# Moving the routed-output residual add in the last pass over the tiles from GpSimd to the Vector engine, with the gather pacing on GpSimd adjusted

A Trainium2 kernel in raw Bass, reviewed for correctness before it was run.

## The reference

~~~python
import numpy as np
import jax
import jax.numpy as jnp
def _softmax(x, axis=-1):
    return jax.nn.softmax(x, axis=axis)
def _gelu(x):
    return jax.nn.gelu(x, approximate=True)
def _silu(x):
    return jax.nn.silu(x)
def _sigmoid(x):
    return jax.nn.sigmoid(x)
def _layernorm(x, axis=-1, eps=1e-05):
    m = jnp.mean(x, axis=axis, keepdims=True)
    v = jnp.var(x, axis=axis, keepdims=True)
    return (x - m) / jnp.sqrt(v + eps)
def _scatter_add(tgt, idx, src, axis=0):
    return tgt.at[idx].add(src)
def _segment_sum(src, seg, n):
    return jax.ops.segment_sum(src, seg, n)
kernel_name = 'mk_flamingo_gated_d2_seqx_r8_c8ef26'
def setup_inputs(seed: int=0):
    np.random.seed(seed)
    _w = jnp.asarray
    def _rec_inputs():
        import jax
        import jax.numpy as jnp
        _rk = jax.random.key(seed)
        x = -0.0002928 + 1 * jax.random.normal(jax.random.fold_in(_rk, 1), (64, 64, 128), jnp.float32)
        _lenS = 64 - jax.random.randint(jax.random.fold_in(_rk, 7), (64,), 0, max(1, 64 // 4) + 1, jnp.int32)
        _lenS2 = 64 - jax.random.randint(jax.random.fold_in(_rk, 8), (64,), 0, max(1, 64 // 4) + 1, jnp.int32)
        _ctx_2048P = jax.random.normal(jax.random.fold_in(_rk, 11), (64, 16, 256), jnp.float32)
        _ctx_2048c = jax.random.dirichlet(jax.random.fold_in(_rk, 511), 0.3 * jnp.ones((16,), jnp.float32), (64, 64))
        _ctx_2048t = jnp.einsum('bsk,bkd->bsd', _ctx_2048c, _ctx_2048P)
        _ctx_2048t = _ctx_2048t * jax.lax.rsqrt(jnp.mean(jnp.square(_ctx_2048t)) + 1e-12) * 0.953939
        ctx_2048 = -0.000514642 + 1.00011 * (_ctx_2048t + 0.3 * jax.random.normal(jax.random.fold_in(_rk, 611), (64, 64, 256), jnp.float32))
        _validS = jnp.arange(64)[None, :] < _lenS[:, None]
        _validS2 = jnp.arange(64)[None, :] < _lenS2[:, None]
        _causal = jnp.tril(jnp.ones((64, 64), dtype=bool))
        mask_BxS2_if0 = jnp.where(jnp.ones((64, 64), dtype=bool), 4, 0).astype(jnp.int32)
        _g = jax.random.normal(jax.random.fold_in(_rk, 9001), (2, 2), jnp.float32)
        _g = jnp.sign(_g) * jnp.maximum(jnp.abs(_g), 1.0) + (_g == 0) * 1.0
        g_xattn = _g[0]
        g_ffn = _g[1]
        return (x, ctx_2048, mask_BxS2_if0, g_xattn, g_ffn)
    x, ctx_2048, mask_BxS2_if0, g_xattn, g_ffn = _rec_inputs()
    def _L0_xattn_setup():
        import jax, jax.numpy as jnp
        import numpy as np
        NUM_HEADS = 16
        key = jax.random.key(seed)
        ks = jax.random.split(key, 5)
        dim = 128
        B, N, N_c = (4, 128, 32)
        x = jax.random.normal(ks[0], (B, N, dim), dtype=jnp.float32)
        context = jax.random.normal(ks[1], (B, N_c, 2 * dim), dtype=jnp.float32)
        w_qkv = jax.random.normal(ks[2], (3 * dim, dim), dtype=jnp.float32) * 0.02
        w_proj = jax.random.normal(ks[3], (dim, dim), dtype=jnp.float32) * 0.02
        b_proj = jax.random.normal(ks[4], (dim,), dtype=jnp.float32) * 0.02
        return {'x': x, 'context': context, 'w_qkv': w_qkv, 'w_proj': w_proj, 'b_proj': b_proj}
    _L0_xattn_all = _L0_xattn_setup()
    _L0_xattn_in = {k: v for k, v in _L0_xattn_all.items() if k in ('w_qkv', 'w_proj', 'b_proj')}
    del _L0_xattn_all
    def _L0_ffn_setup():
        import jax, jax.numpy as jnp
        import numpy as np
        H = 128
        I = 256
        E = 8
        B, S = (2, 128)
        def _swiglu(x, wg, wu, wd):
            return jax.nn.silu(x @ wg) * (x @ wu) @ wd
        key = jax.random.key(seed)
        ks = jax.random.split(key, 8)
        sc_h = 1.0 / np.sqrt(H)
        sc_i = 1.0 / np.sqrt(I)
        return {'hidden_states': jax.random.normal(ks[0], (B, S, H), jnp.float32), 'gate_w': jax.random.normal(ks[1], (H, E), jnp.float32) * sc_h, 'sh_gate': jax.random.normal(ks[2], (H, I), jnp.float32) * sc_h, 'sh_up': jax.random.normal(ks[3], (H, I), jnp.float32) * sc_h, 'sh_down': jax.random.normal(ks[4], (I, H), jnp.float32) * sc_i, 'rt_gate': jax.random.normal(ks[5], (E, H, I), jnp.float32) * sc_h, 'rt_up': jax.random.normal(ks[6], (E, H, I), jnp.float32) * sc_h, 'rt_down': jax.random.normal(ks[7], (E, I, H), jnp.float32) * sc_i}
    _L0_ffn_all = _L0_ffn_setup()
    _L0_ffn_in = {k: v for k, v in _L0_ffn_all.items() if k in ('gate_w', 'sh_gate', 'sh_up', 'sh_down', 'rt_gate', 'rt_up', 'rt_down')}
    del _L0_ffn_all
    def _L1_xattn_setup():
        import jax, jax.numpy as jnp
        import numpy as np
        B, L, P = (4, 512, 128)
        D_MODEL = 128
        D_GLOBAL = 256
        HEADDIM = 32
        EPSILON = 0.001
        RMS_EPS = 1e-05
        def rmsnorm(x, g, eps=RMS_EPS):
            var = jnp.mean(jnp.square(x), axis=-1, keepdims=True)
            return x * jax.lax.rsqrt(var + eps) * g
        def _hnet_depool(h, h_patch_full, patch_lens):
            h_patch = h_patch_full[..., :D_MODEL]
            bsz, plen = (h_patch.shape[0], h_patch.shape[1])
            seqlen = h.shape[1]
            logp = jnp.full((bsz, plen), -EPSILON, dtype=jnp.float32)
            bidx = jnp.cumsum(patch_lens, axis=1) - 1
            boundary_mask = jnp.zeros((bsz, seqlen), dtype=jnp.int32)
            boundary_mask = boundary_mask.at[jnp.arange(bsz)[:, None], bidx].set(1)
            dt = (-jnp.log(-jnp.expm1(logp))).astype(h_patch.dtype)
            x = h_patch / dt[..., None]
            n_heads = D_MODEL // HEADDIM
            A = -jnp.ones((n_heads,), dtype=jnp.float32)
            bcoef = jnp.exp(logp).astype(h_patch.dtype)
            x4 = x.reshape(bsz, plen, n_heads, HEADDIM)
            a = jnp.exp(dt[:, :, None] * A[None, None, :])
            u = (dt * bcoef)[:, :, None, None] * x4
            a_b = jnp.broadcast_to(a[..., None], u.shape)
            def comb(lft, rgt):
                aL, uL = lft
                aR, uR = rgt
                return (aL * aR, uL * aR + uR)
            _, s = jax.lax.associative_scan(comb, (a_b, u), axis=1)
            depool = s.reshape(bsz, plen, D_MODEL)
            plug = jnp.clip(jnp.cumsum(boundary_mask, axis=1) - 1, 0, plen - 1)
            depool_out = depool[jnp.arange(bsz)[:, None], plug]
            return depool_out + h
        key = jax.random.key(seed)
        k1, k2, k3, k4 = jax.random.split(key, 4)
        embeds = jax.random.normal(k1, (B, L, D_MODEL), dtype=jnp.float32)
        patch_embeds = jax.random.normal(k2, (B, P, D_GLOBAL), dtype=jnp.float32)
        patch_lens = jnp.full((B, P), L // P, dtype=jnp.int64)
        W_in = jax.random.normal(k3, (D_MODEL, D_MODEL), dtype=jnp.float32) * 0.02
        b_in = jnp.zeros((D_MODEL,), dtype=jnp.float32)
        g_res = jnp.ones((D_MODEL,), dtype=jnp.float32)
        g_init = jnp.ones((D_GLOBAL,), dtype=jnp.float32)
        return {'embeds': embeds, 'patch_embeds': patch_embeds, 'patch_lens': patch_lens, 'W_in': W_in, 'b_in': b_in, 'g_res': g_res, 'g_init': g_init}
    _L1_xattn_all = _L1_xattn_setup()
    _L1_xattn_in = {k: v for k, v in _L1_xattn_all.items() if k in ('W_in', 'b_in', 'g_res', 'g_init')}
    del _L1_xattn_all
    def _L1_ffn_setup():
        import jax, jax.numpy as jnp
        import numpy as np
        TOP_K = 2
        key = jax.random.key(seed)
        ks = jax.random.split(key, 5)
        B, S, H, E = (2, 128, 128, 8)
        return {'hidden_states': jax.random.normal(ks[0], (B, S, H), dtype=jnp.float32), 'router_w': jax.random.normal(ks[1], (E, H), dtype=jnp.float32) * 0.02, 'router_b': jax.random.normal(ks[2], (E,), dtype=jnp.float32) * 0.02, 'expert_w': jax.random.normal(ks[3], (E, H, H), dtype=jnp.float32) * 0.02, 'expert_b': jax.random.normal(ks[4], (E, H), dtype=jnp.float32) * 0.02}
    _L1_ffn_all = _L1_ffn_setup()
    _L1_ffn_in = {k: v for k, v in _L1_ffn_all.items() if k in ('router_w', 'router_b', 'expert_w', 'expert_b')}
    del _L1_ffn_all
    return {'x': x, 'ctx_2048': ctx_2048, 'mask_BxS2_if0': mask_BxS2_if0, 'g_xattn': g_xattn, 'g_ffn': g_ffn, 'L0_xattn_w_qkv': _L0_xattn_in['w_qkv'], 'L0_xattn_w_proj': _L0_xattn_in['w_proj'], 'L0_xattn_b_proj': _L0_xattn_in['b_proj'], 'L0_ffn_gate_w': _L0_ffn_in['gate_w'], 'L0_ffn_sh_gate': _L0_ffn_in['sh_gate'], 'L0_ffn_sh_up': _L0_ffn_in['sh_up'], 'L0_ffn_sh_down': _L0_ffn_in['sh_down'], 'L0_ffn_rt_gate': _L0_ffn_in['rt_gate'], 'L0_ffn_rt_up': _L0_ffn_in['rt_up'], 'L0_ffn_rt_down': _L0_ffn_in['rt_down'], 'L1_xattn_W_in': _L1_xattn_in['W_in'], 'L1_xattn_b_in': _L1_xattn_in['b_in'], 'L1_xattn_g_res': _L1_xattn_in['g_res'], 'L1_xattn_g_init': _L1_xattn_in['g_init'], 'L1_ffn_router_w': _L1_ffn_in['router_w'], 'L1_ffn_router_b': _L1_ffn_in['router_b'], 'L1_ffn_expert_w': _L1_ffn_in['expert_w'], 'L1_ffn_expert_b': _L1_ffn_in['expert_b']}
def reference(x, ctx_2048, mask_BxS2_if0, g_xattn, g_ffn, L0_xattn_w_qkv, L0_xattn_w_proj, L0_xattn_b_proj, L0_ffn_gate_w, L0_ffn_sh_gate, L0_ffn_sh_up, L0_ffn_sh_down, L0_ffn_rt_gate, L0_ffn_rt_up, L0_ffn_rt_down, L1_xattn_W_in, L1_xattn_b_in, L1_xattn_g_res, L1_xattn_g_init, L1_ffn_router_w, L1_ffn_router_b, L1_ffn_expert_w, L1_ffn_expert_b):
    import jax
    import jax.numpy as jnp
    def _L0_xattn_ref(x, context, w_qkv, w_proj, b_proj):
        import jax, jax.numpy as jnp
        import numpy as np
        NUM_HEADS = 16
        B, N, C = x.shape
        H = NUM_HEADS
        D = C // H
        scale = D ** (-0.5)
        qkv = (x @ w_qkv.T).reshape(B, N, 3, H, D).transpose(2, 0, 3, 1, 4)
        q, k, v = (qkv[0], qkv[1], qkv[2])
        N_c = context.shape[1]
        kv = context.reshape(B, N_c, 2, H, D).transpose(2, 0, 3, 1, 4)
        extra_k, extra_v = (kv[0], kv[1])
        k = jnp.concatenate([extra_k, k], axis=2)
        v = jnp.concatenate([extra_v, v], axis=2)
        dtype = q.dtype
        attn = jnp.einsum('bhnd,bhmd->bhnm', q * scale, k).astype(jnp.float32)
        attn = jax.nn.softmax(attn, axis=-1).astype(dtype)
        out = jnp.einsum('bhnm,bhmd->bhnd', attn, v)
        out = out.transpose(0, 2, 1, 3).reshape(B, N, C)
        return out @ w_proj.T + b_proj
    def _L0_ffn_ref(hidden_states, gate_w, sh_gate, sh_up, sh_down, rt_gate, rt_up, rt_down):
        import jax, jax.numpy as jnp
        import numpy as np
        H = 128
        I = 256
        E = 8
        B, S = (2, 128)
        def _swiglu(x, wg, wu, wd):
            return jax.nn.silu(x @ wg) * (x @ wu) @ wd
        b, s, h = hidden_states.shape
        x = hidden_states.reshape(-1, h)
        logits = x @ gate_w
        top_val = jnp.max(logits, axis=-1, keepdims=True)
        top_id = jnp.argmax(logits, axis=-1)
        score = jax.nn.sigmoid(top_val)
        xs = x * score
        g = jnp.einsum('th,ehi->eti', xs, rt_gate)
        u = jnp.einsum('th,ehi->eti', xs, rt_up)
        act = jax.nn.silu(g) * u
        y = jnp.einsum('eti,eih->eth', act, rt_down)
        onehot = jax.nn.one_hot(top_id, E, dtype=x.dtype)
        routed = jnp.einsum('eth,te->th', y, onehot)
        shared = _swiglu(x, sh_gate, sh_up, sh_down)
        return (shared + routed).reshape(b, s, h)
    def _L1_xattn_ref(embeds, patch_embeds, patch_lens, W_in, b_in, g_res, g_init):
        import jax, jax.numpy as jnp
        import numpy as np
        B, L, P = (4, 512, 128)
        D_MODEL = 128
        D_GLOBAL = 256
        HEADDIM = 32
        EPSILON = 0.001
        RMS_EPS = 1e-05
        def rmsnorm(x, g, eps=RMS_EPS):
            var = jnp.mean(jnp.square(x), axis=-1, keepdims=True)
            return x * jax.lax.rsqrt(var + eps) * g
        def _hnet_depool(h, h_patch_full, patch_lens):
            h_patch = h_patch_full[..., :D_MODEL]
            bsz, plen = (h_patch.shape[0], h_patch.shape[1])
            seqlen = h.shape[1]
            logp = jnp.full((bsz, plen), -EPSILON, dtype=jnp.float32)
            bidx = jnp.cumsum(patch_lens, axis=1) - 1
            boundary_mask = jnp.zeros((bsz, seqlen), dtype=jnp.int32)
            boundary_mask = boundary_mask.at[jnp.arange(bsz)[:, None], bidx].set(1)
            dt = (-jnp.log(-jnp.expm1(logp))).astype(h_patch.dtype)
            x = h_patch / dt[..., None]
            n_heads = D_MODEL // HEADDIM
            A = -jnp.ones((n_heads,), dtype=jnp.float32)
            bcoef = jnp.exp(logp).astype(h_patch.dtype)
            x4 = x.reshape(bsz, plen, n_heads, HEADDIM)
            a = jnp.exp(dt[:, :, None] * A[None, None, :])
            u = (dt * bcoef)[:, :, None, None] * x4
            a_b = jnp.broadcast_to(a[..., None], u.shape)
            def comb(lft, rgt):
                aL, uL = lft
                aR, uR = rgt
                return (aL * aR, uL * aR + uR)
            _, s = jax.lax.associative_scan(comb, (a_b, u), axis=1)
            depool = s.reshape(bsz, plen, D_MODEL)
            plug = jnp.clip(jnp.cumsum(boundary_mask, axis=1) - 1, 0, plen - 1)
            depool_out = depool[jnp.arange(bsz)[:, None], plug]
            return depool_out + h
        h = rmsnorm(embeds, g_res)
        h = jnp.einsum('bld,ed->ble', h, W_in) + b_in
        h_patch = rmsnorm(patch_embeds, g_init)
        return _hnet_depool(h, h_patch, patch_lens)
    def _L1_ffn_ref(hidden_states, router_w, router_b, expert_w, expert_b):
        import jax, jax.numpy as jnp
        import numpy as np
        TOP_K = 2
        logits = jnp.einsum('bsh,eh->bse', hidden_states, router_w) + router_b
        routing_weights = jax.nn.softmax(logits, axis=-1)
        _, top_k_indices = jax.lax.top_k(routing_weights, TOP_K)
        E = router_w.shape[0]
        mask = jax.nn.one_hot(top_k_indices, E, dtype=hidden_states.dtype).sum(axis=-2)
        out = jnp.einsum('bse,ehd,bsd->bsh', mask, expert_w, hidden_states)
        out = out + jnp.einsum('bse,eh->bsh', mask, expert_b)
        return out
    x = x + jnp.tanh(g_xattn[0]) * _L0_xattn_ref(_layernorm(x, axis=-1), ctx_2048, L0_xattn_w_qkv, L0_xattn_w_proj, L0_xattn_b_proj)
    x = x + jnp.tanh(g_ffn[0]) * _L0_ffn_ref(_layernorm(x, axis=-1), L0_ffn_gate_w, L0_ffn_sh_gate, L0_ffn_sh_up, L0_ffn_sh_down, L0_ffn_rt_gate, L0_ffn_rt_up, L0_ffn_rt_down)
    x = x + jnp.tanh(g_xattn[1]) * _L1_xattn_ref(_layernorm(x, axis=-1), ctx_2048, mask_BxS2_if0, L1_xattn_W_in, L1_xattn_b_in, L1_xattn_g_res, L1_xattn_g_init)
    x = x + jnp.tanh(g_ffn[1]) * _L1_ffn_ref(_layernorm(x, axis=-1), L1_ffn_router_w, L1_ffn_router_b, L1_ffn_expert_w, L1_ffn_expert_b)
    return x
_drawn_inputs = setup_inputs
def setup_inputs(seed=0):
    import zlib
    import numpy as np
    out = dict(_drawn_inputs(seed))
    spreads = {'g_ffn': (-1.0, 0.6),
     'L1_xattn_b_in': (0.0, 0.1),
     'L1_xattn_g_res': (1.0, 0.2),
     'L1_xattn_g_init': (1.0, 0.2)}
    factors = {'L0_xattn_w_qkv': 3.692, 'L1_ffn_expert_b': 3.806}
    for name, (base, spread) in spreads.items():
        noise = np.random.default_rng([zlib.crc32(name.encode()), seed]).standard_normal(out[name].shape)
        drawn = base * np.exp(spread * noise) if base else spread * noise
        out[name] = jnp.asarray(drawn.astype(out[name].dtype))
    for name, factor in factors.items():
        out[name] = (out[name] * factor).astype(out[name].dtype)
    return out
~~~

## The kernel before

This version passed the check below.

Parts that the change does not touch are left out, as marked.

~~~python
from contextlib import ExitStack
import numpy as np
import concourse.bass as bass
from concourse import mybir
F32 = mybir.dt.float32
F16 = mybir.dt.float16
BF16 = mybir.dt.bfloat16
I32 = mybir.dt.int32
U32 = mybir.dt.uint32
ALU = mybir.AluOpType
ACT = mybir.ActivationFunctionType
AX = mybir.AxisListType
ds = bass.ds
P = 128
CREDIT = 2
TURN = 4
EPS = 1e-5
class Tile:
    def __init__(self, n, turn=None, unroll=TURN):
        self.n, self.turn = n, turn
        self.t = n if turn is None else n + unroll * turn
        self.pair = n // 2 if turn is None else n // 2 + unroll // 2 * turn
        self.quad = n // 4 if turn is None else n // 4 + turn
        self.par, self.slot = n % 2, n % 4
    def cols(self, width):
        return ds(self.t * width, width)
    def done(self, per_tile=1, event=0):
# ... lines 28 to 63 left out
def flamingo_gated_two_layers(nc, x, ctx_k, ctx_v_swapped, consts, gates, w_qkv, w_proj, b_proj, gate_w,
                              sh_gate_up, sh_down, rt_gate_up, rt_down, patch_mask, w_in, b_in, g_res, g_init,
                              router_w, router_b, expert_w, expert_b, out):
    NT = x.shape[1] // P
    D = P
    H, HD = 16, 8
    HG, G = 4, 4
    SEQ = 64
    E = 8
    FF = 256
    PAIRS = P // SEQ
    NS = (NT * P + E * (P - 1)) // P
    NS += -NS % TURN
    CT = 4
    NC = NT // CT
    EARLY = NC // 2
    LAGS = 6
    REGION = NT * P + P
    SPARE = NS - NT
    AHEAD = 3
    with ExitStack() as ctx:
        def sb(name, shape, dt=F32):
            return ctx.enter_context(nc.sbuf_tensor(name, shape, dt))
        def sem(name):
            return ctx.enter_context(nc.semaphore(name))
        X = sb("X", [P, NT * D])
        CK = sb("CK", [P, NT * D])
        CV = sb("CV", [P, NT * D])
        VALL = sb("VALL", [P, NT * D])
        CW = [P, P, P, P, E, E, NS, 1, SEQ, TURN * E]
        CO = [sum(CW[:i]) for i in range(len(CW))]
# ... lines 95 to 128 left out
        XNT = sb("XNT", [P, NT * P])
# ... lines 130 to 166 left out
        YS = sb("YS", [P, 4, D])
# ... lines 168 to 208 left out
        DP = CV
# ... lines 210 to 216 left out
        ROWS = E * REGION + SPARE * P
        sorted_x = nc.dram_tensor("sorted_x", (ROWS, D), F32).ap()
        sorted_y = nc.dram_tensor("sorted_y", (NS * P, D), F32).ap()
        PS = ctx.enter_context(nc.psum_tensor("PS", [P, 8, 512], F32))
# ... lines 221 to 245 left out
        TILE_CHUNKS = [(0, 2), (2, 8), (8, NT)]
# ... lines 247 to 263 left out
        S = {n: sem("a_" + n) for n in names.split()}
# ... lines 265 to 291 left out
        wst_in = [sem(f"wst_in{c}") for c in range(4)]
        for n in "turned turned_kept lifted gated acted down kept".split():
            S["e_" + n] = sem("e_" + n)
        stored = [sem(f"stored{c}") for c in range(4)]
        y_in = [sem(f"y_in{c}") for c in range(4)]
        squared = sem("squared")
        sq_summed = sem("sq_summed")
        swap_in = sem("swap_in")
        crms_step = sem("crms_step")
        plug_step = sem("plug_step")
        for n in "hp_ready depooled dp_kept plugged picked placed put".split():
            S["c_" + n] = sem("c_" + n)
        for n in ("x2 stats moments vars roots means shifts hn_ready hnT_done hnT_kept added mixed x3 stats2 moments2 "
                  "normed xnT_done xnT_kept routed choice spread mask_turned mask_kept masked "
                  "summed out_ready").split():
            S["l_" + n] = sem("l_" + n)
        out_done = sem("out_done")
        block = ctx.enter_context(nc.Block())
        def arrived(eng, sems, tile):
            if tile is not None and tile.turn is None:
                for c, (lo, _) in enumerate(TILE_CHUNKS):
                    if tile.n == lo:
                        eng.wait_ge(sems[c], 16 if c < 2 else 48)
                        eng.nop(nofuse=True)
        def zero_tails(eng, half):
            eng.wait_ge(tails_known, 1)
# ... lines 318 to 320 left out
        def quad_credit(eng, *entries):
            for name, per_quad in entries:
                eng.sem_inc(S[name], per_quad)
        def credit(eng, *entries):
            for name, per_tile in entries:
                eng.sem_inc(S[name], CREDIT * per_tile)
        @block.sync
        def _(sp):
# ... lines 329 to 345 left out
            def turn_stack(s):
                sp.wait_ge(S["hi_ready"], s.done())
                sp.wait_ge(S["lo_ready"], s.done())
                sp.wait_ge(S["scored_t"], s.freed(4, 3, back=16))
                sp.nop(nofuse=True)
                sp.dma_start_transpose(qc[:, s.slot], stack[:, s.par, 0, 0:H, :].rearrange("p h c -> p (h c)"))\
                    .then_inc(stack_turned[s.par], 16)
# ... lines 353 to 355 left out
                    turn_stack(s)
                if a:
                    sp.wait_ge(S["max_kept"], a.done())
                    sp.dma_start(qc[24:P:32, a.slot, :, :], mT[:, a.par, :]).then_inc(shift_placed[a.par], 16)
            walk(sp, NT, LAGS, step)
            zero_tails(sp, 0)
            sp.wait_ge(rows_known, 1)
            sp.wait_ge(spare_zero, 16)
            sp.wait_ge(tails_zero, 16 * E)
            sp.wait_ge(scattered, 16 * NT)
            def load_rows(stage):
                l = stage(0)
                if l:
                    if not (l.turn is None and l.n < 4):
                        sp.wait_ge(S["e_turned"], l.freed(back=4))
                    row = sp.value_load(rows_of[0:1, ds(l.t, 1)], min_val=0, max_val=ROWS - P)
                    sp.dma_start(xs[:, l.slot, :], sorted_x[ds(row, P)]).then_inc(xs_in[l.slot], 16)
            walk(sp, NS, 2, load_rows)
            def store_out(stage):
                o = stage(12)
                if o:
                    sp.wait_ge(S["l_out_ready"], o.done())
                    sp.dma_start(out[:, o.cols(D)], X[:, o.cols(D)]).then_inc(out_done, 16)
            walk(sp, NT, 12, store_out, looped=False)
            sp.wait_ge(out_done, 16 * NT)
        @block.gpsimd
        def _(pool):
            credit(pool, ("rstd_ready", 1), ("var_eps", 1), ("bias_added", 1), ("v_spread", 1),
                   ("v_half", 1), ("r_copied", 1), ("r_var_eps", 1))
            quad_credit(pool, ("k_score", 2), ("k_summed", 3))
            credit(pool, *((n, 1) for n in "l_x2 l_vars l_roots l_means l_shifts l_added".split()))
            pool.memset(idle[:], 0.0).then_inc(idle_zero, 1)
            pool.memset(halfneg[:], -0.5)
            pool.memset(epsc[:], EPS)
            pool.memset(two_eps[:, 0:1], EPS * EPS / (1 + EPS))
            pool.memset(two_eps[:, 1:2], EPS)
            pool.memset(minus[:], -1.0)
            pool.memset(halves[:], -0.5)
            pool.memset(b1[:], 0.0)
            pool.memset(stack[:, 0], 0.0).then_inc(pool_consts, 1)
            pool.wait_ge(pool_consts, 1)
            pool.memset(stack[:, 0, 1:3, 0:H, 24:25], 1.0).then_inc(pool_consts, 1)
            late_loads = ((shd, sh_down), (rdn, rt_down), (w1, expert_w), (winT, w_in), (gres, g_res),
                          (rw1, router_w), (rb1, router_b), *((b1[32 * k:32 * k + E], expert_b) for k in range(3)),
                          *((ginit4[:, q * D:q * D + D], g_init) for q in range(CT)),
                          *((binB4[:, q * D:q * D + D], b_in) for q in range(CT)))
            def sum_onehots(e):
                pool.wait_ge(S["k_ranked"], e.quad_done())
                pool.tensor_tensor(pairs[:], onehot[:, 0:2, :], onehot[:, 2:4, :], ALU.add).then_inc(S["k_summed"], 1)
                pool.wait_ge(S["k_summed"], e.quad_done(3, 0))
                pool.tensor_tensor(four[:], pairs[:, 0:1, :], pairs[:, 1:2, :], ALU.add).then_inc(S["k_summed"], 1)
                pool.wait_ge(S["k_summed"], e.quad_done(3, 1))
                pool.tensor_tensor(before[:], before[:], four[:], ALU.add).then_inc(S["k_summed"], 1)
            def step(stage):
                l, f, a, m, k, e, o = (stage(i) for i in (0, 1, 4, 7, 13, 14, 16))
                if m:
                    pool.wait_ge(S["r_moments"], m.done())
                    pool.tensor_tensor(ve2[:, m.par:m.par + 1], mv2[:, m.par, 1:2], epsc[:], ALU.add)\
                        .then_inc(S["r_var_eps"], 1)
                    pool.tensor_copy(mvr[:, ds(m.t, 1)], mv2[:, m.par, 0:1])
                    pool.wait_ge(S["r_var_eps"], m.done())
                    pool.tensor_tensor(rstdr[:, ds(m.t, 1)], ve2[:, m.par:m.par + 1], halfneg[:], ALU.pow)\
                        .then_inc(S["r_copied"], 1)
                if a:
# ... lines 420 to 424 left out
                    for half in range(2):
# ... lines 426 to 430 left out
                        pool.tensor_copy(vp[rows, a.par, half, :, 0:HD],
                                         XN2[rows, a.t, 0:D].rearrange("p (h d) -> p h d", h=H))
                        pool.tensor_copy(vp[rows, a.par, 1 - half, :, 0:HD],
                                         CV[rows, a.cols(D)].rearrange("p (h d) -> p h d", h=H))\
                            .then_inc(S["v_spread" if half else "v_half"], 1)
                    pool.wait_ge(S["v_spread"], a.done())
# ... lines 437 to 443 left out
                if f:
                    pool.wait_ge(S["normed"], f.done())
                    if f.turn is None and f.n == 0:
                        pool.wait_ge(weights_ready, 3)
                    xt = X[:, f.cols(D)]
                    pool.tensor_tensor(xt, xt, bproj[:], ALU.add).then_inc(S["bias_added"], 1)
                if k and k.n == NT - TURN - 1:
                    sum_onehots(k)
                if k and k.slot == 3 and k.n < NT - 2 * TURN:
                    pool.wait_ge(S["k_faded"], k.quad_done())
                    rows = XN2[:, 4 * k.quad:4 * k.quad + 4, :]
                    pool.tensor_scalar(score[:], faded[:], 0.5, 0.5, ALU.mult, ALU.add).then_inc(S["k_score"], 1)
                    pool.wait_ge(S["r_normed"], k.done())
# ... lines 457 to 461 left out
                if o:
                    pool.wait_ge(S["k_placed"], o.quad_done(2, 1))
                    pool.wait_ge(S["k_score"], o.quad_done(2, 1))
                    pool.indirect_dma_start(out=sorted_x,
                                            out_offset=bass.IndirectOffsetOnAxis(ap=posu[:, o.t:o.t + 1], axis=0),
                                            in_=XN2[:, o.t, :], in_offset=None).then_inc(scattered, 16)
                if l and l.n == 1:
                    pool.memset(vp[:], 1.0)
# ... lines 470 to 481 left out
            def load_weights_and_store(stage):
                l, d = stage(0), stage(6)
                if l:
                    if l.slot == 0:
                        pool.reg_mov(four_experts, pool.value_load(texp[0:1, ds(l.quad, 1)], min_val=0, max_val=E ** 4 - 1))
                    four = pool.snap(four_experts, min_val=0, max_val=E ** 4 - 1)
                    pool.reg_mov(expert_of, four // E ** l.slot % E)
# ... lines 489 to 500 left out
            def context_scales(k):
                if k == 0:
                    pool.wait_ge(sq_summed, 2 * NC + 2)
                    for q in range(PAIRS):
                        pool.dma_start(ssv[SEQ * q:SEQ * q + SEQ, 1, :], ssv[SEQ * (1 - q):SEQ * (2 - q), 0, :])\
                            .then_inc(swap_in, 16)
                elif k == 3:
                    pool.wait_ge(swap_in, 32)
                    pool.tensor_tensor(crms[:], ssk[:], ssv[:, 1, :], ALU.add).then_inc(crms_step, 1)
                    pool.wait_ge(crms_step, 1)
                    pool.tensor_scalar(crms[:], crms[:], 0.5 / D, EPS, ALU.mult, ALU.add).then_inc(crms_step, 1)
                elif k == 4:
                    crms_power(slice(0, 2 * CT))
                elif k == 5:
                    crms_power(slice(2 * CT, 4 * CT))
            walk(pool, NS, 6, load_weights_and_store, drain=context_scales)
            def gather(t):
                pool.indirect_dma_start(out=XN2[:, t, 0:D], out_offset=None, in_=sorted_y,
                                        in_offset=bass.IndirectOffsetOnAxis(ap=places[:, t:t + 1], axis=0))\
                    .then_inc(y_in[t % 4], 16)
            pool.wait_ge(places_known, 1)
            for done in stored:
                pool.wait_ge(done, 16 * (NS // 4))
            for t in range(AHEAD):
                gather(t)
            def last_step(stage):
                x, v, f, a = (stage(i) for i in (0, 2, 4, 6))
                if x:
                    if x.t + AHEAD < NT:
                        gather(x.t + AHEAD)
                    if x.slot == 0:
                        pool.wait_ge(S["h_added"], Tile(x.quad).done())
                    pool.wait_ge(y_in[x.slot], 16 * (x.quad + 1))
                    pool.tensor_tensor(X[:, x.cols(D)], X[:, x.cols(D)], XN2[:, x.t, 0:D], ALU.add)\
                        .then_inc(S["l_x2"], 1)
                if v or a:
                    turn = v.done() if v else a.done() + 4
                    both = slice(0 if v else 1, 2 if a else 1)
                    par = (v or a).par
                    if v:
                        pool.wait_ge(S["l_moments"], v.done())
                        pool.wait_ge(S["l_hn_ready"], v.freed())
                    if a:
                        pool.wait_ge(S["l_moments2"], a.done())
                        pool.wait_ge(S["l_normed"], a.freed())
                    pool.tensor_tensor(vv[:, par, both], mm[:, par, both, 1], two_eps[:, both], ALU.add)\
                        .then_inc(S["l_vars"], 1)
                    pool.tensor_tensor(nm[:, par, both], mm[:, par, both, 0], minus[:, both], ALU.mult)\
                        .then_inc(S["l_means"], 1)
                    pool.wait_ge(S["l_vars"], turn)
                    pool.tensor_tensor(roots[:, par, both], vv[:, par, both], halves[:, both], ALU.pow)\
                        .then_inc(S["l_roots"], 1)
                    pool.wait_ge(S["l_means"], turn)
                    pool.wait_ge(S["l_roots"], turn)
                    pool.tensor_tensor(shifts[:, par, both], nm[:, par, both], roots[:, par, both], ALU.mult)\
                        .then_inc(S["l_shifts"], 1)
                if f:
                    pool.wait_ge(S["l_hn_ready"], f.done())
                    if f.slot == 0:
                        pool.wait_ge(S["c_put"], Tile(f.quad).done())
                    pool.tensor_tensor(X[:, f.cols(D)], X[:, f.cols(D)], DP[:, f.cols(D)], ALU.add)\
                        .then_inc(S["l_added"], 1)
                if x and x.t == 2:
                    crms_power(slice(4 * CT, NT))
            walk_flat(NT, 12, last_step)
        @block.scalar
        def _(act):
            credit(act, ("xnT_kept", 1), ("exped", 4), ("on_kept", 1), ("hi_ready", 1), ("v_kept", 1),
                   ("max_kept", 1), ("o_kept", 1), ("ctx_hi", 1), ("q_kept", 1), ("ctx_kept", 1),
                   ("r_xnT_kept", 1))
            quad_credit(act, ("k_faded", 1))
            credit(act, ("h_gated", 2), ("e_turned_kept", 1), ("e_gated", 1), ("c_hp_ready", 1),
                   ("l_hn_ready", 1), ("l_hnT_kept", 1), ("l_normed", 1), ("l_xnT_kept", 1), ("l_mask_kept", 1))
            act.wait_ge(gate_in, 16)
            nc.scalar.activation(tgate[:], gate[:], ACT.Tanh).then_inc(gates_ready, 1)
            def ctx_hi(f):
                arrived(act, ck_in, f)
                act.wait_ge(S["ctx_turned"], f.freed())
                nc.scalar.copy(parts(f.par, 2, 8, 0, 16).rearrange("p h (c d) -> p h c d", c=2),
                               twice_over(CK[:, f.cols(D)].rearrange("p (h d) -> p h d", h=H)))\
                    .then_inc(S["ctx_hi"], 1)
            def exp_chunk(b, j):
# ... lines 583 to 585 left out
            def step(stage):
# ... lines 587 to 622 left out
                if f:
# ... lines 624 to 629 left out
                    last.then_inc(S["hi_ready"], 1)
                    nc.scalar.copy(XN2[:, ds(f.t, 1), 0:D], PS[:, 4, 3 * P:4 * P].unsqueeze(1)).then_inc(S["v_kept"], 1)
                if l:
                    if l.turn is None and l.n == 0:
# ... lines 634 to 637 left out
                if c:
                    act.wait_ge(S["r_xnT_done"], c.done())
                    nc.scalar.copy(XNT[:, c.cols(P)], PS[:, 6, 2 * P:3 * P]).then_inc(S["r_xnT_kept"], 1)
                if b:
                    act.wait_ge(S["o_turned"], b.freed())
# ... lines 643 to 715 left out
            def last_step(stage):
                l, f, n, b, m = (stage(i) for i in (3, 4, 7, 8, 10))
                if l:
                    act.wait_ge(S["l_hnT_done"], l.freed())
                    act.wait_ge(S["l_shifts"], l.done())
                    nc.scalar.activation(hn[:, l.par, :], X[:, l.cols(D)], ACT.Identity,
                                         bias=shifts[:, l.par, 0:1], scale=roots[:, l.par, 0:1]).then_inc(S["l_hn_ready"], 1)
                if n:
                    act.wait_ge(S["l_xnT_done"], n.freed())
                    act.wait_ge(S["l_shifts"], n.done() + 4)
                    nc.scalar.activation(xn[:, n.par, :], X[:, n.cols(D)], ACT.Identity, bias=shifts[:, n.par, 1:2],
                                         scale=roots[:, n.par, 1:2]).then_inc(S["l_normed"], 1)
                if f:
                    act.wait_ge(S["l_mixed"], f.freed())
                    act.wait_ge(S["l_hnT_done"], f.done())
                    nc.scalar.copy(hnT[:, f.par, :], PS[:, 0, 0:P]).then_inc(S["l_hnT_kept"], 1)
                if b:
                    if not (b.turn is None and b.n < 2):
                        act.wait_ge(S["l_masked"], b.freed(back=4))
                    act.wait_ge(S["l_xnT_done"], b.done())
                    nc.scalar.copy(xnT4[:, b.slot, :], PS[:, 2, 0:P]).then_inc(S["l_xnT_kept"], 1)
                if m:
                    act.wait_ge(S["l_summed"], m.freed())
                    act.wait_ge(S["l_mask_turned"], m.done())
                    nc.scalar.copy(mask1T[:, m.par, :], bank16(0)[0:3 * 32, 512:512 + P]).then_inc(S["l_mask_kept"], 1)
            walk(act, NT, 12, last_step, early=filling, looped=False)
        @block.vector
        def _(dve):
            credit(dve, ("stats", 1), ("moments", 1), ("normed", 1), ("lo_ready", 1), ("ctx_stacked", 1),
                   ("k_kept", 1), ("maxed", 4), ("recip_ready", 1),
                   ("o_normed", 1), ("x_updated", 1), ("r_stats", 1), ("r_moments", 1), ("r_normed", 1))
            quad_credit(dve, ("k_choice", 5), ("k_placed", 2))
            credit(dve, ("h_acted", 2), ("h_added", 1), ("e_acted", 1), ("e_kept", 1),
                   *((n, 1) for n in ("c_dp_kept c_picked c_put l_stats l_moments l_x3 l_stats2 l_moments2 "
                                      "l_masked l_out_ready").split()), ("l_choice", 4))
            dve.sem_inc(sq_summed, 2)
            dve.memset(stack[:, 1], 0.0).then_inc(odd_stack, 1)
            dve.wait_ge(odd_stack, 1)
            dve.memset(stack[:, 1, 1:3, 0:H, 24:25], 1.0).then_inc(odd_stack, 1)
            def first_weights():
                dve.wait_ge(qkv_in, 16)
                dve.tensor_scalar(wqkv[:, 0:D], wqkv[:, 0:D], float(HD) ** -0.5, None, ALU.mult).then_inc(qkv_ready, 1)
                dve.wait_ge(consts_in, 16)
                dve.tensor_copy(ident16[:], identf).then_inc(weights_ready, 1)
            def other_weights():
                dve.wait_ge(weights_in, 48)
                dve.wait_ge(gates_ready, 1)
                dve.tensor_scalar(bproj[:], bproj[:], tgate[:, 0:1], None, ALU.mult).then_inc(weights_ready, 1)
                dve.tensor_scalar(wproj[:], wproj[:], tgate[:, 0:1], None, ALU.mult).then_inc(weights_ready, 1)
            def sequence_ends():
                dve.wait_ge(mask_in, 16)
                dve.memset(onesf[:], 1.0).then_inc(ends_step, 1)
                dve.tensor_copy(pm[:, 0, :], pm_i[:]).then_inc(ends_step, 1)
                dve.wait_ge(ends_step, 2)
                dve.tensor_tensor_scan(pm[:, 1, :], onesf[0:SEQ, 0:SEQ], pm[:, 0, :], -1.0, ALU.mult, ALU.add)\
                    .then_inc(ends_step, 1)
                dve.wait_ge(ends_step, 3)
                dve.tensor_scalar(pm[:, 2, :], pm[:, 1, :], 0.0, float(SEQ), ALU.is_lt, ALU.mult).then_inc(ends_step, 1)
                dve.wait_ge(ends_step, 4)
                dve.tensor_tensor(ends16[:, 0, :], pm[:, 1, :], pm[:, 2, :], ALU.add).then_inc(ends_step, 1)
                dve.tensor_copy(ends16[:, 1, :], place_no[0:SEQ]).then_inc(ends_step, 1)
            no8 = exp_no8.unsqueeze(1).to_broadcast([P, TURN, E])
            logits = PS[:, 6, 3 * P:3 * P + TURN * E].rearrange("p (t e) -> p t e", e=E)
            ranks = PS[:, 6, 3 * P + TURN * E:3 * P + 2 * TURN * E].rearrange("p (t e) -> p t e", e=E)
            counts = PS[:, 6, 3 * P + 2 * TURN * E:3 * P + 2 * TURN * E + E]
# ... lines 781 to 801 left out
            def place(k):
                dve.wait_ge(S["k_ranked"], k.quad_done())
                dve.tensor_tensor(mine[:], ranks, onehot[:], ALU.mult).then_inc(S["k_placed"], 1)
                dve.wait_ge(S["k_placed"], k.quad_done(2, 0))
                dve.tensor_reduce(posu[:, ds(k.quad * TURN, TURN)], mine[:], AX.X, ALU.max).then_inc(S["k_placed"], 1)
                if k.turn is None and k.n >= NT - 2 * TURN:
                    dve.wait_ge(S["k_faded"], k.quad_done())
                    rows = XN2[:, 4 * k.quad:4 * k.quad + 4, :]
                    dve.tensor_scalar(score[:], faded[:], 0.5, 0.5, ALU.mult, ALU.add).then_inc(S["k_score"], 1)
                    dve.wait_ge(S["r_normed"], k.done())
# ... lines 812 to 818 left out
            def step(stage):
# ... lines 820 to 823 left out
                if l:
                    arrived(dve, x_in, l)
                    dve.bn_stats(st[:, l.par, :], X[:, l.cols(D)]).then_inc(S["stats"], 1)
                if m:
                    dve.wait_ge(S["bias_added"], m.done())
                    dve.wait_ge(S["projected"], m.done())
                    dve.tensor_tensor(X[:, m.cols(D)], PS[:, 6, P:2 * P], X[:, m.cols(D)], ALU.add)\
                        .then_inc(S["x_updated"], 1)
                if g and g.slot == 3:
# ... lines 833 to 837 left out
                if m:
                    dve.wait_ge(S["x_updated"], m.done())
                    dve.nop(nofuse=True)
                    dve.bn_stats(str_[:, m.par, :], X[:, m.cols(D)]).then_inc(S["r_stats"], 1)
                if l:
                    dve.wait_ge(S["stats"], l.done())
                    dve.nop(nofuse=True)
                    dve.bn_aggr(mv[:, l.par, :], st[:, l.par, :]).then_inc(S["moments"], 1)
                if l and l.turn is None and l.n == 0:
                    first_weights()
# ... lines 848 to 897 left out
            def shared_add(c):
                dve.wait_ge(S["h_down"], Tile(c).done())
                xc = X[:, c * CT * D:(c + 1) * CT * D]
                dve.tensor_tensor(xc, PS[:, down_bank(c), :], xc, ALU.add).then_inc(S["h_added"], 1)
            def products_in_drain(k):
                if k == 0:
# ... lines 904 to 1018 left out
            def sorted_step(stage):
                l, s, d = stage(0), stage(3), stage(5)
                if d:
                    dve.wait_ge(S["e_down"], d.done())
                    if not (d.turn is None and d.n < 4):
                        dve.wait_ge(stored[d.slot], 16 * d.quad)
                    dve.tensor_copy(YS[:, d.slot, :], PS[:, 6 + d.par, 0:D]).then_inc(S["e_kept"], 1)
                if s:
# ... lines 1027 to 1053 left out
                    last = dve.tensor_scalar(
                        pick[rows, l.par, :].rearrange("p (t s) -> p t s", t=CT)[:, :, SEQ * q:SEQ * q + SEQ],
                        PS[rows, 2, 0:CT * SEQ].rearrange("p (t s) -> p t s", t=CT),
                        patch_no[rows], None, ALU.is_equal)
                last.then_inc(S["c_picked"], 1)
            def depooled(c):
                f = Tile(c)
                if c == 0:
                    dve.wait_ge(late_ready, 6)
                dve.wait_ge(S["c_placed"], f.freed())
                dve.wait_ge(S["c_depooled"], f.done())
                dve.tensor_tensor(dp[:, f.par, :], PS[:, 7, :], ginit4[:], ALU.mult).then_inc(S["c_dp_kept"], 1)
            def put_down(c):
                dve.wait_ge(S["c_placed"], Tile(c).done())
                dve.tensor_tensor(DP[:, c * CT * D:(c + 1) * CT * D], PS[:, 3, :], binB4[:], ALU.add)\
                    .then_inc(S["c_put"], 1)
            def filling(s):
                if s == 0:
                    dve.wait_ge(S["e_down"], Tile(NS - 1).done())
                if 1 <= s <= NC:
                    shared_product(EARLY + (s - 1) // 2, (s - 1) % 2)
                    put_down(s - 1)
                if s < NC:
                    depooled(s)
                    pick_plugs(s)
                if s % 2 == 0 and 2 <= s <= NC:
                    shared_add(EARLY + s // 2 - 1)
            def last_step(stage):
                w, a, r, m, o = (stage(i) for i in (1, 6, 9, 10, 12))
                if w:
                    dve.wait_ge(S["l_x2"], w.done())
                    dve.bn_stats(st[:, w.par, :], X[:, w.cols(D)]).then_inc(S["l_stats"], 1)
                if a:
                    dve.wait_ge(S["l_added"], a.done())
                    dve.wait_ge(S["l_mixed"], a.done())
                    dve.tensor_tensor(X[:, a.cols(D)], PS[:, 1, 0:D], X[:, a.cols(D)], ALU.add).then_inc(S["l_x3"], 1)
                if w:
                    dve.wait_ge(S["l_shifts"], w.freed())
                    dve.wait_ge(S["l_stats"], w.done())
                    dve.nop(nofuse=True)
                    dve.bn_aggr(mm[:, w.par, 0, :], st[:, w.par, :]).then_inc(S["l_moments"], 1)
                if a:
                    dve.wait_ge(S["l_x3"], a.done())
                    dve.nop(nofuse=True)
                    dve.bn_stats(str_[:, a.par, :], X[:, a.cols(D)]).then_inc(S["l_stats2"], 1)
                if r:
                    dve.wait_ge(S["l_routed"], r.done())
                    dve.nop(nofuse=True)
                    dve.max(mx8[:, r.par, :], PS[:, 3, 0:E]).then_inc(S["l_choice"], 1)
                if a:
                    dve.wait_ge(S["l_shifts"], a.freed() + 4)
                    dve.wait_ge(S["l_stats2"], a.done())
                    dve.nop(nofuse=True)
                    dve.bn_aggr(mm[:, a.par, 1, :], str_[:, a.par, :]).then_inc(S["l_moments2"], 1)
                if r:
                    dve.wait_ge(S["l_choice"], r.done(4, 0))
                    dve.nop(nofuse=True)
                    dve.max_index(ix8[:, r.par, :], mx8[:, r.par, :], PS[:, 3, 0:E]).then_inc(S["l_choice"], 1)
                if m:
                    dve.wait_ge(S["l_spread"], m.done())
                    dve.wait_ge(S["l_summed"], m.freed())
                    dve.tensor_tensor(z[:, m.par], PS[:, 4:6, :].rearrange("p b (e t) -> p (b e) t", t=P),
                                      xnT4[:, m.slot, :].unsqueeze(1).to_broadcast([P, E, P]), ALU.mult)\
                        .then_inc(S["l_masked"], 1)
                if r:
                    both = [P, 2, E]
                    dve.wait_ge(S["l_choice"], r.done(4, 1))
                    dve.tensor_tensor(picked[:, r.par], exp_no.unsqueeze(1).to_broadcast(both),
                                      ix8[:, r.par, 0:2].unsqueeze(2).to_broadcast(both), ALU.is_equal)\
                        .then_inc(S["l_choice"], 1)
                if o:
                    dve.wait_ge(S["l_summed"], o.done())
                    dve.tensor_tensor(X[:, o.cols(D)], PS[:, 6 + o.par, 0:D], X[:, o.cols(D)], ALU.add)\
                        .then_inc(S["l_out_ready"], 1)
                if r:
                    dve.wait_ge(S["l_mask_turned"], r.freed())
                    dve.wait_ge(S["l_spread"], r.freed())
                    dve.wait_ge(S["l_choice"], r.done(4, 2))
                    copies = [P, 3 * 32 // E, E]
                    dve.tensor_tensor(mask1[:, r.par, :].rearrange("p (c e) -> p c e", e=E),
                                      picked[:, r.par, 0:1, :].to_broadcast(copies),
                                      picked[:, r.par, 1:2, :].to_broadcast(copies), ALU.add).then_inc(S["l_choice"], 1)
            walk(dve, NT, 12, last_step, lead=filling, looped=False)
        @block.tensor
        def _(pe):
            credit(pe, ("xnT_done", 1), ("qkv_done", 1), ("qk_turned", 1), ("ctx_turned", 1), ("scored", 4),
                   ("max_turned", 1), ("scored_t", 4), ("averaged", 4), ("o_turned", 1), ("on_turned", 1),
                   ("projected", 1), ("r_xnT_done", 1), ("r_routed", 1))
            quad_credit(pe, ("k_ranked", 1))
            credit(pe, *((n, 1) for n in ("h_down e_turned e_lifted e_down c_plugged c_depooled c_placed l_hnT_done "
                                          "l_mixed l_xnT_done l_routed l_spread l_mask_turned l_summed").split()),
                   ("h_lifted", 2))
            def keep_busy(times, bank):
# ... lines 1147 to 1214 left out
            def shared_down(c):
# ... lines 1216 to 1221 left out
                pe.wait_ge(S["h_acted"], Tile(c).done(2, 1))
                pe.wait_ge(S["h_added"], Tile(c).freed(back=2 if c < EARLY else 1))
                for q in range(CT):
                    for i in range(2):
# ... lines 1226 to 1257 left out
            def step(stage):
# ... lines 1259 to 1373 left out
                if rt:
                    if past in (6, 7, 8):
                        keep_busy(4, 4)
                    pe.wait_ge(S["r_normed"], rt.done())
                    nc.tensor.transpose(PS[:, 6, 2 * P:3 * P], XN2[:, rt.t, 0:D], identf).then_inc(S["r_xnT_done"], 1)
                if b:
                    average(b, 2)
# ... lines 1381 to 1386 left out
            def sorted_step(stage):
# ... lines 1388 to 1390 left out
                if f:
                    pe.wait_ge(S["e_turned_kept"], f.freed())
                    pe.wait_ge(xs_in[f.slot], 16 * (f.quad + 1))
                    nc.tensor.transpose(PS[:, f.par, 0:P], xs[:, f.slot, 0:D], identf).then_inc(S["e_turned"], 1)
                if s:
                    pe.wait_ge(S["e_acted"], s.freed())
                    pe.wait_ge(wst_in[s.slot], 16 * (s.quad + 1))
                    pe.wait_ge(S["e_turned_kept"], s.done())
                    for i in range(4):
# ... lines 1400 to 1444 left out
            def filling(s):
                if s == 0:
                    pe.wait_ge(S["h_added"], Tile(EARLY - 1).done())
                    shared_lift(EARLY, 0)
                if 1 <= s <= NC:
# ... lines 1450 to 1457 left out
                if s == NC + 1:
                    pe.wait_ge(S["c_put"], Tile(NC - 1).done())
                    pe.wait_ge(S["h_added"], Tile(NC - 1).done())
            pe.wait_ge(bias_ready, 20)
            pe.wait_ge(late_ready, 8)
            def last_step(stage):
                f, s, b, r, m, y = (stage(i) for i in (4, 5, 8, 9, 10, 11))
                if r:
                    pe.wait_ge(S["l_choice"], r.freed(4, 1, back=4))
                    pe.wait_ge(S["l_xnT_kept"], r.done())
                    nc.tensor.matmul(PS[:, 3, 0:E], xnT4[:, r.slot, :], rw1[:, 0:E], start=True, stop=False)
                    nc.tensor.matmul(PS[:, 3, 0:E], ones16[:], rbs[:], start=False, stop=True)\
                        .then_inc(S["l_routed"], 1)
                if m:
                    pe.wait_ge(S["l_masked"], m.freed(back=1))
                    pe.wait_ge(S["l_choice"], m.done(4, 3))
                    for e in range(E):
                        last = nc.tensor.matmul(PS[:, 4 + e // 4, e % 4 * P:e % 4 * P + P],
# ... lines 1476 to 1493 left out
                if y:
                    pe.wait_ge(S["l_out_ready"], y.freed())
                    pe.wait_ge(S["l_masked"], y.done())
                    for e in range(E):
                        nc.tensor.matmul(PS[:, 6 + y.par, 0:D], z[:, y.par, e, :], w1[:, e * D:e * D + D],
# ... lines 1499 to 1508 left out
def constants(ns):
# ... lines 1510 to 1517 left out
    region[0] = np.tile(np.arange(8) * 33 * P, 4)
# ... lines 1519 to 1521 left out
def kernel(**inputs):
# ... lines 1523 to 1559 left out
    args = [nc.dram_tensor(k, v.shape, _mybir.dt.from_np(v.dtype), kind="ExternalInput").ap() for k, v in arrays.items()]
    args.append(nc.dram_tensor("out_dram", (128, nt * 128), _mybir.dt.float32, kind="ExternalOutput").ap())
# ... lines 1562 to 1565 left out
~~~

## The change

In the last pass over the tiles, adding the gathered expert rows to the residual `X` is taken off GpSimd, which already issues the gathers and does the small norm arithmetic. The Vector engine now waits for the gathered tile itself, adds it, and computes the batch statistics after another tile's add has filled the gap. GpSimd keeps prefetching gathers `AHEAD` tiles in front and waits on the preceding tile's arrival to keep the four `y_in` semaphores paced. The `l_x2` credit moves to the Vector engine with the increment.

~~~diff
--- before.py
+++ after.py
@@ -382,9 +382,9 @@
         def _(pool):
             credit(pool, ("rstd_ready", 1), ("var_eps", 1), ("bias_added", 1), ("v_spread", 1),
                    ("v_half", 1), ("r_copied", 1), ("r_var_eps", 1))
             quad_credit(pool, ("k_score", 2), ("k_summed", 3))
-            credit(pool, *((n, 1) for n in "l_x2 l_vars l_roots l_means l_shifts l_added".split()))
+            credit(pool, *((n, 1) for n in "l_vars l_roots l_means l_shifts l_added".split()))
             pool.memset(idle[:], 0.0).then_inc(idle_zero, 1)
             pool.memset(halfneg[:], -0.5)
             pool.memset(epsc[:], EPS)
             pool.memset(two_eps[:, 0:1], EPS * EPS / (1 + EPS))
@@ -527,13 +527,10 @@
                 x, v, f, a = (stage(i) for i in (0, 2, 4, 6))
                 if x:
                     if x.t + AHEAD < NT:
                         gather(x.t + AHEAD)
-                    if x.slot == 0:
-                        pool.wait_ge(S["h_added"], Tile(x.quad).done())
-                    pool.wait_ge(y_in[x.slot], 16 * (x.quad + 1))
-                    pool.tensor_tensor(X[:, x.cols(D)], X[:, x.cols(D)], XN2[:, x.t, 0:D], ALU.add)\
-                        .then_inc(S["l_x2"], 1)
+                    if x.t >= 1:
+                        pool.wait_ge(y_in[(x.t - 1) % 4], 16 * ((x.t - 1) // 4 + 1))
                 if v or a:
                     turn = v.done() if v else a.done() + 4
                     both = slice(0 if v else 1, 2 if a else 1)
                     par = (v or a).par
@@ -746,9 +743,9 @@
                    ("o_normed", 1), ("x_updated", 1), ("r_stats", 1), ("r_moments", 1), ("r_normed", 1))
             quad_credit(dve, ("k_choice", 5), ("k_placed", 2))
             credit(dve, ("h_acted", 2), ("h_added", 1), ("e_acted", 1), ("e_kept", 1),
                    *((n, 1) for n in ("c_dp_kept c_picked c_put l_stats l_moments l_x3 l_stats2 l_moments2 "
-                                      "l_masked l_out_ready").split()), ("l_choice", 4))
+                                      "l_masked l_out_ready l_x2").split()), ("l_choice", 4))
             dve.sem_inc(sq_summed, 2)
             dve.memset(stack[:, 1], 0.0).then_inc(odd_stack, 1)
             dve.wait_ge(odd_stack, 1)
             dve.memset(stack[:, 1, 1:3, 0:H, 24:25], 1.0).then_inc(odd_stack, 1)
@@ -1080,14 +1077,20 @@
                     shared_add(EARLY + s // 2 - 1)
             def last_step(stage):
                 w, a, r, m, o = (stage(i) for i in (1, 6, 9, 10, 12))
                 if w:
-                    dve.wait_ge(S["l_x2"], w.done())
-                    dve.bn_stats(st[:, w.par, :], X[:, w.cols(D)]).then_inc(S["l_stats"], 1)
+                    dve.wait_ge(S["h_added"], Tile(w.quad).done())
+                    dve.wait_ge(y_in[w.slot], 16 * (w.quad + 1))
+                    dve.tensor_tensor(X[:, w.cols(D)], X[:, w.cols(D)], XN2[:, w.t, 0:D], ALU.add)\
+                        .then_inc(S["l_x2"], 1)
                 if a:
                     dve.wait_ge(S["l_added"], a.done())
                     dve.wait_ge(S["l_mixed"], a.done())
                     dve.tensor_tensor(X[:, a.cols(D)], PS[:, 1, 0:D], X[:, a.cols(D)], ALU.add).then_inc(S["l_x3"], 1)
+                if w:
+                    dve.wait_ge(S["l_x2"], w.done())
+                    dve.nop(nofuse=True)
+                    dve.bn_stats(st[:, w.par, :], X[:, w.cols(D)]).then_inc(S["l_stats"], 1)
                 if w:
                     dve.wait_ge(S["l_shifts"], w.freed())
                     dve.wait_ge(S["l_stats"], w.done())
                     dve.nop(nofuse=True)
~~~

## The check

The check is the build for the chip, then a run in the instruction-level simulator with its race detector on. The run must end, and the outputs must be finite and agree with the reference within bounds. The ways it can end:

A. it passes
B. a data race: two accesses to the same memory (SBUF, PSUM or DRAM) that nothing orders, a PSUM bank conflict among them
C. a semaphore race: a wait that different increments can meet, or an increment or clear that is not ordered with a wait and can change what the wait sees
D. deadlock or hang: instructions wait on each other for ever, whether the build finds the cycle, the simulator stops, or the run times out
E. NaN or inf turns up in an output or on the way
F. wrong values: finite, but they differ from the reference by more than the check allows
G. a read of memory that was never written or still holds another tile's data, or an access out of bounds
H. the build refuses the kernel: no space, an operand or instruction that the hardware rules do not allow, or a check of the builder such as low-precision accumulation
I. the chip stops the program with an error

## The review, before the run

Shapes first: 64·64 tokens give NT = 32 tiles, NC = 8 chunks, AHEAD = 3, and four semaphores `y_in[t % 4]`.

**Checked and found safe**

- `X` against the shared-expert add: `shared_add` runs on the Vector engine, and the new code waits `S["h_added"], Tile(w.quad).done()` before reading. Waiting on every tile instead of only at slot 0 is harmless.
- No new cycle from that wait. Before, the Vector engine waited on `l_x2`, which GpSimd raised only after the same `h_added` value, so the dependency is unchanged.
- `X` add to `bn_stats`: `wait_ge(S["l_x2"], w.done())` plus `nop` stands between them. The credit of 2 moved to the Vector list, so the counts stay 2 + n + 1. Every visible wait on `l_x2` is on the Vector engine.
- Later users of `X`: ScalarE's `hn` and GpSimd's `DP` add follow through `l_stats`, `l_moments`, `l_vars`, `l_shifts` and `l_hn_ready`. That chain is intact.
- `bn_stats` now comes after the `a` add, and `w` = `a` + 5. The `l_added(a)` it sits behind needs only earlier tiles' moments. `bn_aggr` for `w` was already behind that add.
- `st[:, w.par]` reuse: same engine, with `l_stats` waited before `bn_aggr`. The previous `bn_aggr` on that parity is ordered by the existing `l_stats` wait of the trip before.
- `XN2[:, t, 0:D]` has one slot per tile, so gathers do not overwrite one another.
- Numerics: the same fp32 add of the same operands.

**Least trusted place: the `y_in` semaphores**

`gather(t)` adds 16 to `y_in[t % 4]`, and tile t waits for 16·(t//4 + 1). That value identifies gather t only if gather t+4 cannot start before gather t has landed.

In the old code, step x issued `gather(x + 3)` and then waited for `y_in` of tile x. Step x+1 therefore issued gather x+4 only after gather x had been waited for. Each semaphore had one DMA in flight.

In the new code, step x issues `gather(x.t + AHEAD)` and only afterwards runs `pool.wait_ge(y_in[(x.t - 1) % 4], ...)`. Since (x + 3) % 4 = (x − 1) % 4, the gather just issued uses the very semaphore about to be waited on.

With numbers: gathers 0, 1 and 2 go out before the walk. Step 0 issues gather 3 and waits for no gather. Step 1 issues gather 4 on `y_in[0]`, then waits `y_in[0] >= 16`. Gathers 0 and 4 are now both in flight on `y_in[0]`. GpSimd's wait and the Vector engine's `dve.wait_ge(y_in[w.slot], 16)` for tile 0 can both be met by increments from either gather. The same overlap recurs for the pairs (t, t+4), t from 0 to 27.

Could another wait close it? At step s, before its gather, GpSimd's latest news comes from step s−1. There `l_moments` covers tile s−3. `l_moments2` of tile s−7 comes from Vector trip s−1, which waited for gather s−2. Gather s+3 needs gather s−1. Every path is one tile short or more, and at step 1 there is none.

Sharing the GpSimd queue does not order completions. The Trainium skill's page "DMA: Bandwidth & Descriptors" says that two DMAs in flight on one semaphore can let a wait pass on the later one's early completions, and asks for one semaphore per in-flight slot. Four gathers are outstanding at most safely; this schedule permits five.

On hardware the result could be a stale `XN2` read. In the check, the ambiguous wait should be reported first, as a semaphore race. Placing the wait for x−1 before the gather would restore the order.

**Chances:** A 9%, B 6%, C 81%, D 1%, E 0.5%, F 1%, G 1%, H 0.5%, I 0%.

Forecast: C

## The result

The version failed with a semaphore race.

~~~text
SemaphoreRace: Pool (I-1700) waits for semaphore $213 y_in0 >= 16, which can be met by Pool (I-1685) (incremented it to 16) and also by Pool (I-1697) (incremented it to 32): on hardware the wait may pass after either.
~~~

## The repair

A later version passed the same check. Against the failing version:

~~~diff
--- before.py
+++ after.py
@@ -509,33 +509,33 @@
                     pool.tensor_tensor(crms[:], ssk[:], ssv[:, 1, :], ALU.add).then_inc(crms_step, 1)
                     pool.wait_ge(crms_step, 1)
                     pool.tensor_scalar(crms[:], crms[:], 0.5 / D, EPS, ALU.mult, ALU.add).then_inc(crms_step, 1)
                 elif k == 4:
                     crms_power(slice(0, 2 * CT))
                 elif k == 5:
                     crms_power(slice(2 * CT, 4 * CT))
             walk(pool, NS, 6, load_weights_and_store, drain=context_scales)
             def gather(t):
+                if t >= 4:
+                    pool.wait_ge(y_in[t % 4], 16 * (t // 4))
                 pool.indirect_dma_start(out=XN2[:, t, 0:D], out_offset=None, in_=sorted_y,
                                         in_offset=bass.IndirectOffsetOnAxis(ap=places[:, t:t + 1], axis=0))\
                     .then_inc(y_in[t % 4], 16)
             pool.wait_ge(places_known, 1)
             for done in stored:
                 pool.wait_ge(done, 16 * (NS // 4))
             for t in range(AHEAD):
                 gather(t)
             def last_step(stage):
                 x, v, f, a = (stage(i) for i in (0, 2, 4, 6))
                 if x:
                     if x.t + AHEAD < NT:
                         gather(x.t + AHEAD)
-                    if x.t >= 1:
-                        pool.wait_ge(y_in[(x.t - 1) % 4], 16 * ((x.t - 1) // 4 + 1))
                 if v or a:
                     turn = v.done() if v else a.done() + 4
                     both = slice(0 if v else 1, 2 if a else 1)
                     par = (v or a).par
                     if v:
                         pool.wait_ge(S["l_moments"], v.done())
                         pool.wait_ge(S["l_hn_ready"], v.freed())
                     if a:
                         pool.wait_ge(S["l_moments2"], a.done())
~~~

## Which parts matter

Each of these was run through the same check:

- only the part of the repair at lines 518 to 518 (from `pool.indirect_dma_start(out=XN2[:, t, 0:D], out_offset=None, in_=sorte`) of the failing version: passed the check
- only the part of the repair at lines 531 to 532 (from `if x.t >= 1:`) of the failing version: failed with a semaphore race ("SemaphoreRace: DVE (I-5213) waits for semaphore $213 y_in0 >= 16, which can be met by Pool (I-1685) (incremented it to 16) and also by Pool (I-1697) (incremented it to 32): on hardware the wait may pass after either.")

## Why

**The fault.** Tile t's gather adds 16 to `y_in[t % 4]`, and its reader waits for 16·(t // 4 + 1). That count names one gather only if gather t + 4 starts after gather t has landed.

The old code kept this order. Step x issued `gather(x.t + AHEAD)` with AHEAD = 3, then waited for tile x's own arrival before adding. Step x + 1 therefore issued gather x + 4 with gather x already landed.

The change took that wait away together with the add and put this after the gather:

`pool.wait_ge(y_in[(x.t - 1) % 4], 16 * ((x.t - 1) // 4 + 1))`

Since (x + 3) % 4 = (x − 1) % 4, the step first issues a gather on one semaphore and then waits on that same semaphore for the previous user. The wait comes one instruction too late.

**The count.** Gathers 0, 1 and 2 go out before the walk. Step 0 issues gather 3, and `if x.t >= 1:` skips its wait. Step 1 issues gather 4 on `y_in[0]`, then waits for `y_in[0] >= 16`. No wait for a gather stands between gathers 0 and 4.

A Pool wait on `y_in0` for 16 occurs only at x = 1, so it is the wait in the message. The values identify the two increments: to 16 is the first gather on that semaphore (tile 0), to 32 the second (tile 4). Either can satisfy `>= 16`.

**The repair.** The deciding lines are the added ones in `gather`:

`if t >= 4:`
`pool.wait_ge(y_in[t % 4], 16 * (t // 4))`

Gather t is now issued only after gather t − 4 has fully counted in, so each semaphore has one gather in flight. The Vector engine's `dve.wait_ge(y_in[w.slot], 16 * (w.quad + 1))` then has one possible cause. This part alone passed the check. It is a cure, not a silencing, because the order that was missing now exists.

Removing the post-gather wait is not needed. For x from 1 to 28, with t = x + 3, its value is 16·((x − 1) // 4 + 1) = 16·(t // 4), the same semaphore and count that `gather` has just waited for. Removed alone, it left the race: the report moved to `DVE (I-5213)`, with the same two increments. The named Pool wait was thus only the first place where the overlap was noticed.

The moved add, the `l_x2` credit, the extra `h_added` waits and the later `bn_stats` are untouched by the repair, and the repaired version passed with them.

**Not settled.** Each failing run printed one report, so the same overlap for later pairs (t, t + 4) follows from the code but is not shown by a run. No run shows whether any value came out wrong.

## On a chip

Harm is possible on a chip: the named Pool wait guards no read, but the Vector engine's wait on the same semaphore does, and it could pass on a mix of gather 0's and gather 4's per-engine increments and let the add read parts of `XN2` that have not landed. This rests on the Trainium skill's page "DMA: Bandwidth & Descriptors", which says that all 16 engines add 1 each on this path and reports stale partitions on trn2 when two DMAs in flight shared one semaphore. This kernel was not run on a chip.

## The review in hindsight

The forecast was C and the place was right. The deciding step was to note that "(x + 3) % 4 = (x − 1) % 4", so "the gather just issued uses the very semaphore about to be waited on", and to count it out to gathers 0 and 4 at step 1. The tool's wait for 16, met by increments to 16 and to 32, is that case.

The review also looked for another wait that might restore the order, and found that "Every path is one tile short". Without that search the modulo clash would have been only a suspicion.

It named the Vector engine's wait as exposed too. The run with only the Pool wait removed confirmed this, since the report then moved to the Vector engine. Its suggested cure, the wait for x − 1 before the gather, is what the repair does: the same semaphore and the same count. No real flaw shows in it.

## What to carry to other kernels

When compute work moves to another engine, ask what the waits that move with it were also pacing. Here the wait in front of the add was what kept gather t + 4 from starting before gather t had landed. With N rotating DMA semaphores, check that transfer t − N has been waited for, directly or through another engine's signal, before transfer t is issued; the same wait one instruction later is too late. If the tool names one ambiguous wait, look for the overlapping increments behind it, since removing the named wait only moved the report to the next waiter.
